# Four-direction selective state-space scan followed by attention and spectral layers

A Trainium2 kernel in raw Bass, and a series of changes to it. Each change is traced through the code, then its result is given.

For each batch, `scans` walks four directions of eight chunks of 512 tokens, and each chunk has sixteen state steps `n`. The tensor engine transposes the scaled input into `p_drive`, the scalar engine computes `decay`, and the vector engine runs `tensor_tensor_scan` into one of four rotating `state` slots, twice per step for the two channel halves. Gpsimd multiplies each slot by `c_wide` into `read` and copies the slot's last scanned column into `carry[:, n, :]`, from which the next chunk of the same direction starts. The engines are ordered by counting semaphores that begin at `START` and whose thresholds use `c.g` (chunks before this one) and `c.q` (steps before this chunk). Normalisation, attention and a spectral convolution follow in later functions.

## The inputs

The reference program's inputs, by name, type and shape:

~~~text
x: float32 [2, 64, 64, 128]
L0_conv_W_in: float32 [512, 128]
L0_conv_conv_w: float32 [256, 1, 3, 3]
L0_conv_conv_b: float32 [256]
L0_conv_x_proj_w: float32 [4, 40, 256]
L0_conv_dt_proj_w: float32 [4, 256, 8]
L0_conv_dt_proj_b: float32 [4, 256]
L0_conv_A_logs: float32 [1024, 16]
L0_conv_Ds: float32 [1024]
L0_conv_ln_w: float32 [256]
L0_conv_ln_b: float32 [256]
L0_conv_W_out: float32 [128, 256]
L1_attn_W: float32 [384, 128]
L1_attn_b: float32 [384]
L1_ffn_sigma: float32 [16]
L1_ffn_phi: float32 [4096, 16]
L1_ffn_M_u: float32 [4, 3, 128, 128]
L1_ffn_M_phi_plus: float32 [4, 16, 128, 128]
L1_ffn_M_phi_minus: float32 [4, 16, 128, 128]
L1_ffn_log_weights: float32 [4]
L1_ffn_gumbel: float32 [4]
~~~

## The kernel

This version passes the check below. Parts that the changes do not touch are left out, as marked.

~~~python
from contextlib import ExitStack
import concourse.bass as bass
import numpy as np
from concourse import mybir
fp32 = mybir.dt.float32
fp32r = mybir.dt.float32r
ALU = mybir.AluOpType
ACT = mybir.ActivationFunctionType
ds = bass.ds
P = 128
NB, H, W, C = 2, 64, 64, 128
T = H * W
DI = 256
DT2 = DI // P
NK, NS, NR = 4, 16, 8
WIN = 16
L = 512
NCH = T // L
START = 16
B_ROW, C_ROW = 32, 64
def scan_order(view, order, group, half):
    if order == 0:
        v = view[:, ds(group * 1024, 1024)].rearrange("p (w i j) -> p i w j", w=4, i=WIN)
        return v[:, half * 8:half * 8 + 8]
    v = view.rearrange("p (w x) -> p w x", w=4)[:, :, ds(group * 256, 256)]
    v = v.rearrange("p w (j i) -> p i w j", j=WIN)
    return v[:, half * 8:half * 8 + 8]
def start_counts(nc, semaphores):
    with nc.Block() as block:
        @block.sync
        def _(sp):
            for x in semaphores:
                for one in x if isinstance(x, list) else [x]:
                    sp.sem_inc(one, START)
def constants(nc, m, io):
    with ExitStack() as ctx:
        sb = lambda n, s, d=fp32: ctx.enter_context(nc.sbuf_tensor(n, s, d))
        sem = lambda n: ctx.enter_context(nc.semaphore(n))
# ... lines 39 to 45 left out
        ps = [ctx.enter_context(nc.psum_tensor(f"wps{i}", [P, 512], fp32)) for i in range(8)]
# ... lines 47 to 67 left out
        def _(sp):
            with nc.allow_non_contiguous_dma(reason="small vectors, one value a channel"):
                for dst, src in loads:
                    sp.dma_start(dst, src).then_inc(loaded, 16)
# ... lines 72 to 90 left out
        def _(act):
            act.wait_ge(loaded, 16 * len(loads))
            act.activation(m.a_neg[:, :, :], m.a_neg[:, :, :], ACT.Exp).then_inc(neg_a, 1)
        @block.vector
        def _(dve):
# ... lines 96 to 111 left out
            def out_of(dst, src, after):
                nonlocal done
                dve.wait_ge(multiplied, after)
                dve.tensor_copy(dst, src).then_inc(copied, 1)
                done += 1
# ... lines 117 to 124 left out
            for i in range(NK * DT2):
                src = ps[i // 4][:, (i % 4) * 40:(i % 4) * 40 + 40]
                out_of(m.xproj[:, i, 0:NR], src[:, 0:NR], 5)
                for kind, row in ((0, B_ROW), (1, C_ROW)):
                    out_of(m.xproj[:, i, row:row + NS], src[:, NR + NS * kind:NR + NS * kind + NS], 5)
            for i in range(2):
                out_of(m.w_dt[0:NR, 4 * i:4 * i + 4, :], ps[2 + i][0:NR, :].rearrange("p (a b) -> p a b", b=P), 6)
# ... lines 132 to 158 left out
def convolution(nc, m, io, b):
    with ExitStack() as ctx:
        sb = lambda n, s, d=fp32: ctx.enter_context(nc.sbuf_tensor(n, s, d))
# ... lines 162 to 169 left out
        pt = [ctx.enter_context(nc.psum_tensor(f"pt{i}", [P, L], fp32)) for i in range(2)]
        pg = ctx.enter_context(nc.psum_tensor("pg", [P, L], fp32))
        pc = [ctx.enter_context(nc.psum_tensor(f"pc{i}", [P, L], fp32)) for i in range(2)]
        pz = [ctx.enter_context(nc.psum_tensor(f"pz{i}", [P, L], fp32)) for i in range(2)]
        block = ctx.enter_context(nc.Block())
        NG = H // WIN
        @block.sync
        def _(sp):
            x_b = io["x"][ds(b, 1), :, :].rearrange("b (t p) c -> p (b t) c", p=P)
            for i in range(4):
                sp.dma_start(x_tok[:, 8 * i:8 * i + 8, :], x_b[:, 8 * i:8 * i + 8, :]).then_inc(s["x_in"][i], 16)
            with sp.Fori(0, NG) as g:
                for half in range(2):
                    sp.wait_ge(s["gated"], START + b * 17 + g * 4 + (2 * half + 3))
                    sp.dma_start(m.gate_dram[ds(b, 1), :, :, ds(g * 1024 + half * L, L)].rearrange("b p t l -> (b p) t l"),
                                 gate[:, half, :, :]).then_inc(s["gate_out"][half], 16)
        @block.gpsimd
        def _(pool):
            for half in range(2):
                pool.wait_ge(s["gate_out"][half], START + b * 64 + 64)
# ... lines 190 to 260 left out
SCAN_SEMAPHORES = [
    "projected", "xd_kept", "c_stored", "c_ready", "c_in0", "c_in1", "b_turned", "b_kept", "step_mm", "step_abs", "step_exp",
    "step_ln", "step", "step_u", "x_turned", "x_kept", "scaled", "driven", "decay", "scanned", "carried", "read_out",
    "summed", "y_kept", "y_turned", "y_added", "y_begun",
]
def scan_semaphores(nc, ctx):
    return {n: ctx.enter_context(nc.semaphore("s_" + n)) for n in SCAN_SEMAPHORES}
class Chunk:
    def __init__(self, b, k, i, place, parity, first=False, last=False):
        self.k, self.parity, self.first, self.last = k, parity, first, last
        self.g = b * (NK * NCH) + (i + k * NCH)
        self.q = b * (NK * NCH * NS) + (i * NS + k * NCH * NS)
        self.start = place == 0
        self.backward = k >= 2
        self.at = (i * -L + (NCH - 1) * L) if self.backward else i * L
def chunk_stream(eng, b, body):
    for k in range(NK):
        after = Chunk(b, k + 1, 0, 0, 0) if k + 1 < NK else None
        head = Chunk(b, k, 0, 0, 0, first=k == 0)
        tail = Chunk(b, k, NCH - 1, NCH - 1, 1, last=k == NK - 1)
        body(head, Chunk(b, k, 1, 1, 1))
        with eng.Fori(0, (NCH - 2) // 2) as j:
            odd, even = (Chunk(b, k, j * 2 + 1, 1, 1), Chunk(b, k, j * 2 + 2, 2, 0))
            body(odd, even)
            body(even, Chunk(b, k, j * 2 + 3, 3, 1))
        body(tail, after)
def scans(nc, m, b):
    s = m.sem_b
    with ExitStack() as ctx:
        sb = lambda n, sh, d=fp32: ctx.enter_context(nc.sbuf_tensor(n, sh, d))
        ps = lambda n, sh: ctx.enter_context(nc.psum_tensor(n, sh, fp32))
        NB4 = L // P
        xd = sb("xd", [P, L])
        b_tok = sb("b_tok", [P, 2, NB4, NS])
        c_wide = sb("c_wide", [P, 2, 4, L])
        step = sb("step", [P, 2, DT2, L])
# ... lines 297 to 299 left out
        decay = sb("decay", [P, 2, DT2, L])
        state = sb("state", [P, 4, DT2, L])
        read = sb("read", [P, 4, DT2, L])
        carry = sb("carry", [P, NS, DT2])
        p_prep = ps("p_prep", [P, L])
        p_b = ps("p_b", [P, L])
# ... lines 306 to 311 left out
        def u_of(c):
            return (m.s1 if c.k % 2 == 0 else m.s2)[:, :, ds(c.at, L)]
        def flip(ap, c):
            return ap[:, ::-1] if c.backward else ap
        def following(c, nxt, n):
            return (c, n) if n < NS else (nxt, n - NS)
        @block.sync
        def _(sp):
            def store_c(c):
                sp.wait_ge(s["xd_kept"], START + c.g + 1)
                sp.dma_start(m.c_dram[c.parity], xd[C_ROW:C_ROW + NS, :]).then_inc(s["c_stored"], 16)
                sp.wait_ge(s["c_stored"], START + c.g * 16 + 16)
                sp.sem_inc(s["c_ready"], 1)
            def widen_c(c, group):
                if not (c.first and group < 2):
                    sp.wait_ge(s["read_out"], START + c.q + (4 * group - 4))
                rows = m.c_dram[c.parity, 4 * group:4 * group + 4, :].rearrange("n l -> (n l)").partition_broadcast(P)
                sp.dma_start(c_wide[:, group % 2, :, :].rearrange("p n l -> p (n l)"), rows).then_inc(
                    s[f"c_in{group % 2}"], 16)
            def body(c, nxt):
                if c.first:
                    store_c(c)
                    widen_c(c, 0)
                    widen_c(c, 1)
                widen_c(c, 2)
                widen_c(c, 3)
                if nxt:
                    store_c(nxt)
                    widen_c(nxt, 0)
                    widen_c(nxt, 1)
            chunk_stream(sp, b, body)
        @block.tensor
        def _(pe):
            def project(c):
                pe.wait_ge(s["x_kept"], START + c.g * 2)
                for t in range(DT2):
                    last = pe.matmul(p_prep[:, :], m.xproj[:, DT2 * c.k + t, :], u_of(c)[:, t, :],
                                     start=t == 0, stop=t == DT2 - 1)
                last.then_inc(s["projected"], 1)
            def turn_b(c):
                pe.wait_ge(s["xd_kept"], START + c.g + 1)
                pe.wait_ge(s["b_kept"], START + c.g)
                pe.wait_ge(s["y_added"], START + (c.g * 2 + -2))
                for i in range(NB4):
                    last = pe.transpose(p_b[:, i * P:i * P + P], xd[:, i * P:i * P + P], m.ident[:, :])
                last.then_inc(s["b_turned"], 1)
            def step_product(c, t):
                if t == 0:
                    pe.wait_ge(s["xd_kept"], START + c.g + 1)
                else:
                    pe.wait_ge(s["step_abs"], START + c.g * 2 + 1)
                pe.matmul(p_prep[:, :], m.w_dt[0:NR, DT2 * c.k + t, :], xd[0:NR, :], start=True,
                          stop=True).then_inc(s["step_mm"], 1)
            def turn_x(c, half):
                if half == 0:
                    pe.wait_ge(s["step_u"], START + c.g + 1)
                else:
                    pe.wait_ge(s["x_kept"], START + c.g * 2 + 1)
                for i in range(2):
                    for t in range(DT2):
                        at = (2 * half + i) * P
                        last = pe.transpose(p_prep[:, i * DI + t * P:i * DI + t * P + P], step_u[:, t, at:at + P],
                                            m.ident[:, :])
                last.then_inc(s["x_turned"], 1)
            def drive(c, n):
                pe.wait_ge(s["scaled"], START + c.q + (n + 1))
                for t in range(DT2):
                    if not (c.first and n < 2):
                        pe.wait_ge(s["scanned"], START + c.q * 2 + (2 * n - 4 + t + 1))
                    for i in range(NB4):
                        last = pe.transpose(p_drive[:, n % 2, t, i * P:i * P + P], scaled[:, n % 2, i, t * P:t * P + P],
                                            m.ident[:, :])
                    last.then_inc(s["driven"], 1)
            def sum_y(c, n):
                if n == 0:
                    pe.wait_ge(s["y_kept"], START + c.g)
                pe.wait_ge(s["read_out"], START + c.q + (n + 1))
                for i in range(NB4):
                    for t in range(DT2):
                        last = pe.matmul(p_y[:, i, t * P:t * P + P], read[:, n % 4, t, i * P:i * P + P], m.ident[:, :],
                                         start=n == 0 and i % 2 == 0 and t == 0, stop=n == NS - 1, is_transpose=True,
                                         skip_group_check=True)
                last.then_inc(s["summed"], 1)
            def turn_y(c, t):
                if t == 0:
                    pe.wait_ge(s["y_kept"], START + c.g + 1)
                    pe.wait_ge(s["b_kept"], START + c.g + (1 if c.last else 2))
                else:
                    pe.wait_ge(s["y_added"], START + c.g * 2 + 1)
                for i in range(NB4):
                    last = pe.transpose(p_b[:, i * P:i * P + P], y_tok[:, i, t * P:t * P + P], m.ident[:, :])
                last.then_inc(s["y_turned"], 1)
            def body(c, nxt):
                if c.first:
                    project(c)
                    turn_b(c)
                    step_product(c, 0)
                    step_product(c, 1)
                    turn_x(c, 0)
                    turn_x(c, 1)
                    drive(c, 0)
                    drive(c, 1)
                for n in range(NS):
                    if not c.first and n in (3, 4):
                        turn_y(Before(c), n - 3)
                    if nxt:
                        if n == 0:
                            project(nxt)
                        if n in (4, 6):
                            step_product(nxt, n // 6)
                        if n == 7:
                            turn_b(nxt)
                        if n in (12, 13):
                            turn_x(nxt, n - 12)
                    of, at = following(c, nxt, n + 2)
                    if of:
                        drive(of, at)
                    if n >= 2:
                        sum_y(c, n - 2)
                    elif not c.first:
                        sum_y(Before(c), NS + n - 2)
                if c.last:
                    sum_y(c, NS - 2)
                    sum_y(c, NS - 1)
                    turn_y(c, 0)
                    turn_y(c, 1)
            chunk_stream(pe, b, body)
        @block.scalar
        def _(act):
            def keep_projection(c):
                act.wait_ge(s["projected"], START + c.g + 1)
                act.wait_ge(s["step_mm"], START + c.g * 2)
                act.wait_ge(s["b_turned"], START + c.g)
                act.wait_ge(s["c_stored"], START + c.g * 16)
                act.copy(xd[:, :], p_prep[:, :]).then_inc(s["xd_kept"], 1)
            def keep_b(c):
                act.wait_ge(s["b_turned"], START + c.g + 1)
                rows = p_b[:, :].rearrange("p (i r) -> p i r", r=P)[:, :, B_ROW:B_ROW + NS]
                act.copy(b_tok[:, c.parity, :, :], rows).then_inc(s["b_kept"], 1)
            def step_bias(c, t):
                act.wait_ge(s["step_mm"], START + c.g * 2 + (t + 1))
                act.wait_ge(s["x_turned"], START + c.g * 2)
                act.wait_ge(s["y_turned"], START + (c.g * 2 + -2))
                bias = m.dt_b[:, DT2 * c.k + t:DT2 * c.k + t + 1]
                act.activation(softplus[:, t, :], p_prep[:, :], ACT.Abs, bias=bias)
                act.activation(step[:, c.parity, t, :], p_prep[:, :], ACT.Relu, bias=bias).then_inc(s["step_abs"], 1)
            def step_exp(c):
                act.wait_ge(s["step_abs"], START + c.g * 2 + 2)
                act.activation(softplus[:, :, :], softplus[:, :, :], ACT.Exp, scale=-1.0).then_inc(s["step_exp"], 1)
            def step_ln(c):
                act.wait_ge(s["step_exp"], START + c.g + 1)
                act.activation(softplus[:, :, :], softplus[:, :, :], ACT.Ln, bias=1.0).then_inc(s["step_ln"], 1)
            def times_b(c, n):
                if n == 0:
                    act.wait_ge(s["b_kept"], START + c.g + 1)
                    act.wait_ge(s["x_kept"], START + c.g * 2 + 2)
                if not (c.first and n < 2):
                    act.wait_ge(s["driven"], START + c.q * 2 + (2 * n - 2))
                for i in range(NB4):
                    last = act.activation(scaled[:, n % 2, i, :], xu_tok[:, c.parity, i, :], ACT.Copy,
                                          scale=b_tok[:, c.parity, i, n:n + 1])
                last.then_inc(s["scaled"], 1)
            def decays(c, n, t):
                if n == 0:
                    act.wait_ge(s["step"], START + c.g + 1)
                if not (c.first and n < 2):
                    act.wait_ge(s["scanned"], START + c.q * 2 + (2 * n - 4 + t + 1))
                act.activation(decay[:, n % 2, t, :], step[:, c.parity, t, :], ACT.Exp,
                               scale=m.a_neg[:, DT2 * c.k + t, n:n + 1]).then_inc(s["decay"], 1)
            preparation = {1: keep_projection, 5: lambda c: step_bias(c, 0), 7: lambda c: step_bias(c, 1),
                           8: step_exp, 9: step_ln, 10: keep_b}
            def body(c, nxt):
                if c.first:
                    keep_projection(c)
                    keep_b(c)
                    step_bias(c, 0)
                    step_bias(c, 1)
                    step_exp(c)
                    step_ln(c)
                    for n in range(2):
                        times_b(c, n)
                    for n in range(2):
                        decays(c, n, 0)
                        decays(c, n, 1)
                    times_b(c, 2)
                for n in range(NS):
                    of, at = following(c, nxt, n + 2)
                    if of:
                        decays(of, at, 0)
                    of, at = following(c, nxt, n + 3)
                    if of:
                        times_b(of, at)
                    of, at = following(c, nxt, n + 2)
                    if of:
                        decays(of, at, 1)
                    if nxt and n in preparation:
                        preparation[n](nxt)
            chunk_stream(act, b, body)
        @block.gpsimd
        def _(pool):
            def step_times_u(c):
                pool.wait_ge(s["step"], START + c.g + 1)
                pool.tensor_tensor(step_u, step[:, c.parity, :, :], u_of(c), ALU.mult).then_inc(s["step_u"], 1)
            def times_c(c, n):
                pool.wait_ge(s["scanned"], START + c.q * 2 + (2 * n + 2))
                if n % 4 == 0:
                    pool.wait_ge(s[f"c_in{n // 4 % 2}"], START + c.g * 32 + (16 * (n // 8) + 16))
                if not (c.first and n < 4):
                    pool.wait_ge(s["summed"], START + c.q + (n - 3))
                wide = c_wide[:, n // 4 % 2, n % 4, :].unsqueeze(1).broadcast_to([P, DT2, L])
                pool.tensor_tensor(read[:, n % 4, :, :], state[:, n % 4, :, :], wide,
                                   ALU.mult).then_inc(s["read_out"], 1)
                end = 0 if c.backward else L - 1
                pool.tensor_copy(carry[:, n, :], state[:, n % 4, :, end]).then_inc(s["carried"], 1)
            def body(c, nxt):
                if c.first:
                    step_times_u(c)
                for n in range(NS):
                    times_c(c, n)
                    if nxt and n == 10:
                        step_times_u(nxt)
            chunk_stream(pool, b, body)
        @block.vector
        def _(dve):
            def begin_y():
                for t in range(DT2):
                    dve.tensor_scalar(m.y[:, t, :], m.s1[:, t, :], m.d_skip[:, 8 + t:9 + t], None,
                                      ALU.mult).then_inc(s["y_begun"], 1)
                dve.wait_ge(s["y_begun"], START + b * 4 + 2)
                for t in range(DT2):
                    y = m.y[:, t, :].rearrange("p (h w) -> p w h", w=W)
                    dve.scalar_tensor_tensor(y, m.s2[:, t, :].rearrange("p (w h) -> p w h", h=H),
                                             m.d_skip[:, 10 + t:11 + t], y, ALU.mult,
                                             ALU.add).then_inc(s["y_begun"], 1)
                dve.wait_ge(s["y_begun"], START + b * 4 + 4)
            def finish_step(c):
                dve.wait_ge(s["step_ln"], START + c.g + 1)
                dve.tensor_tensor(step[:, c.parity, :, :], step[:, c.parity, :, :], softplus,
                                  ALU.add).then_inc(s["step"], 1)
            def keep_x(c, half):
                dve.wait_ge(s["x_turned"], START + c.g * 2 + (half + 1))
                if not c.first:
                    dve.wait_ge(s["scaled"], START + c.q + -NS)
                dve.tensor_copy(xu_tok[:, c.parity, 2 * half:2 * half + 2, :],
                                p_prep[:, :].rearrange("p (i d) -> p i d", d=DI)).then_inc(s["x_kept"], 1)
            def scan(c, n, t):
                dve.wait_ge(s["driven"], START + c.q * 2 + (2 * n + t + 1))
                dve.wait_ge(s["decay"], START + c.q * 2 + (2 * n + t + 1))
                if t == 0:
                    if not (c.first and n < 4):
                        dve.wait_ge(s["read_out"], START + c.q + (n - 3))
                        dve.wait_ge(s["carried"], START + c.q + (n - 3))
                dve.tensor_tensor_scan(flip(state[:, n % 4, t, :], c), flip(decay[:, n % 2, t, :], c),
                                       flip(p_drive[:, n % 2, t, :], c), 0.0 if c.start else carry[:, n, t:t + 1],
                                       ALU.mult, ALU.add).then_inc(s["scanned"], 1)
            def keep_y(c):
                dve.wait_ge(s["summed"], START + c.q + NS)
                dve.wait_ge(s["x_turned"], START + c.g * 2 + (2 if c.last else 4))
                dve.tensor_copy(y_tok, p_y[:, :, :]).then_inc(s["y_kept"], 1)
            def add_y(c, t):
                dve.wait_ge(s["y_turned"], START + c.g * 2 + (t + 1))
                dve.wait_ge(s["y_added"], START + c.g * 2 + t)
                if c.k % 2 == 0:
                    y, p = m.y[:, t, ds(c.at, L)], p_b[:, :]
                else:
                    column = (c.at // W)
                    y = m.y[:, t, :].rearrange("p (h w) -> p w h", w=W)[:, ds(column, L // H), :]
                    p = p_b[:, :].rearrange("p (w h) -> p w h", h=H)
                dve.tensor_tensor(y, y, p, ALU.add).then_inc(s["y_added"], 1)
            def body(c, nxt):
                if c.first:
                    begin_y()
                    finish_step(c)
                    keep_x(c, 0)
                    keep_x(c, 1)
                for n in range(NS):
                    scan(c, n, 0)
                    if n == 2 and not c.first:
                        keep_y(Before(c))
                    if n in (4, 5) and not c.first:
                        add_y(Before(c), n - 4)
                    if nxt and n == 10:
                        finish_step(nxt)
                    if nxt and n in (12, 13):
                        keep_x(nxt, n - 12)
                    scan(c, n, 1)
                if c.last:
                    keep_y(c)
                    add_y(c, 0)
                    add_y(c, 1)
            chunk_stream(dve, b, body)
class Before:
    def __init__(self, c):
        self.g, self.q, self.first = c.g + -1, c.q + -NS, False
        self.last = False
        self.k = c.k - 1 if c.start else c.k
        self.backward = self.k >= 2
        if c.start:
            self.at = 0 if self.backward else (NCH - 1) * L
        else:
            self.at = c.at + (L if self.backward else -L)
OUT_SEMAPHORES = [
    "mean", "centred", "squared", "variance", "deviation", "inverse", "scaled", "affine", "gated", "product",
    "added", "in0", "in1", "out0", "out1",
]
def out_semaphores(nc, ctx):
    return {n: ctx.enter_context(nc.semaphore("o_" + n)) for n in OUT_SEMAPHORES}
def norm_and_project(nc, m, io, b):
    s = m.sem_c
    with ExitStack() as ctx:
        sb = lambda n, sh, d=fp32: ctx.enter_context(nc.sbuf_tensor(n, sh, d))
        ps = lambda n, sh: ctx.enter_context(nc.psum_tensor(n, sh, fp32))
        gate = sb("gate_in", [P, 2, DT2, L])
        x_in = sb("x_in", [P, 2, 4, C])
        centred = sb("centred", [P, 2, DT2, L])
        work = sb("work", [P, 2, DT2, L])
        inv = sb("inv", [P, 2, L])
        t_out = sb("t_out", [P, 2, 4, C])
        p_mean = ps("p_mean", [P, 2, L])
        p_var = ps("p_var", [P, 2, L])
        p_out = ps("p_out", [P, 2, 4, C])
        block = ctx.enter_context(nc.Block())
        N2 = NCH // 2
        def tokens(dram, j, par):
            return dram[ds(b, 1), ds(j * 2 * L + par * L, L), :].rearrange("b (t p) c -> p (b t) c", p=P)
        @block.sync
        def _(sp):
            with sp.Fori(0, N2) as j:
                for par in range(2):
                    sp.wait_ge(s["added"], START + b * NCH + j * 2)
                    sp.dma_start(gate[:, par, :, :],
                                 m.gate_dram[ds(b, 1), :, :, ds(j * 2 * L + par * L, L)].rearrange("b p t l -> (b p) t l")
                                 ).then_inc(s[f"in{par}"], 16)
                    sp.dma_start(x_in[:, par, :, :], tokens(io["x"], j, par)).then_inc(s[f"in{par}"], 16)
                for par in range(2):
                    sp.wait_ge(s["added"], START + b * NCH + (j * 2 + (par + 1)))
                    sp.dma_start(tokens(m.t_dram, j, par), t_out[:, par, :, :]).then_inc(s[f"out{par}"], 16)
        @block.tensor
        def _(pe):
            with pe.Fori(0, N2) as j:
                n0 = b * NCH + j * 2
                for par in range(2):
                    pe.wait_ge(s["centred"], START + n0)
                    for t in range(DT2):
                        last = pe.matmul(p_mean[:, par, :], m.mean256[:, :], m.y[:, t, ds(j * 2 * L + par * L, L)],
                                         start=t == 0, stop=t == DT2 - 1)
                    last.then_inc(s["mean"], 1)
                for par in range(2):
                    pe.wait_ge(s["squared"], START + n0 + (par + 1))
                    for t in range(DT2):
                        last = pe.matmul(p_var[:, par, :], m.mean256[:, :], work[:, par, t, :],
                                         start=t == 0, stop=t == DT2 - 1)
                    last.then_inc(s["variance"], 1)
                for par in range(2):
                    pe.wait_ge(s["gated"], START + n0 + (par + 1))
                    for i in range(4):
                        for t in range(DT2):
                            last = pe.matmul(p_out[:, par, i, :], work[:, par, t, i * P:i * P + P], m.w_o[:, t, :],
                                             start=t == 0, stop=t == DT2 - 1)
                    last.then_inc(s["product"], 1)
        @block.scalar
        def _(act):
            with act.Fori(0, N2) as j:
                n0 = b * NCH + j * 2
                for par in range(2):
                    act.wait_ge(s["centred"], START + n0 + (par + 1))
                    act.wait_ge(s["product"], START + n0)
                    act.activation(work[:, par, :, :], centred[:, par, :, :], ACT.Square).then_inc(s["squared"], 1)
                for par in range(2):
                    act.wait_ge(s["variance"], START + n0 + (par + 1))
                    act.activation(inv[:, par, :], p_var[:, par, :], ACT.Sqrt,
                                   bias=m.eps[:, 0:1]).then_inc(s["deviation"], 1)
                for par in range(2):
                    act.wait_ge(s["scaled"], START + n0 + (par + 1))
                    for t in range(DT2):
                        last = act.activation(work[:, par, t, :], centred[:, par, t, :], ACT.Identity,
                                              bias=m.ln_b[:, t:t + 1], scale=m.ln_w[:, t:t + 1])
                    last.then_inc(s["affine"], 1)
        @block.gpsimd
        def _(pool):
            with pool.Fori(0, N2) as j:
                n0 = b * NCH + j * 2
                for par in range(2):
                    pool.wait_ge(s["affine"], START + n0 + (par + 1))
                    pool.wait_ge(s[f"in{par}"], START + b * (32 * N2) + (j * 32 + 32))
                    pool.tensor_tensor(work[:, par, :, :], work[:, par, :, :], gate[:, par, :, :],
                                       ALU.mult).then_inc(s["gated"], 1)
            for par in range(2):
                pool.wait_ge(s[f"out{par}"], START + (b + 1) * (16 * N2))
# ... lines 701 to 723 left out
def attention(nc, m, t_out_dram):
    NBLK = T // L
    with ExitStack() as ctx:
        sb = lambda n, sh, d=fp32: ctx.enter_context(nc.sbuf_tensor(n, sh, d))
        ps = lambda n, sh: ctx.enter_context(nc.psum_tensor(n, sh, fp32))
        sem = lambda n: ctx.enter_context(nc.semaphore("t_" + n))
# ... lines 730 to 767 left out
        def _(pe):
            with pe.Fori(0, NBLK) as j:
# ... lines 770 to 775 left out
                for w in range(2):
                    for b in range(NB):
                        if w == 0:
                            pe.wait_ge(s["n_ch"], START + j * NB + (b + 1))
                            pe.wait_ge(s["k"], START + j * NB)
                        else:
                            pe.wait_ge(s["qk_max"], START + j * (NB * 2) + (b + 1))
                        pe.matmul(pq[b][:, :], m.w_attn[:, w, :], n_ch[:, b, :], start=True,
# ... lines 784 to 794 left out
                for i in range(4):
                    for b in range(NB):
                        n = j * (NB * 4) + (NB * i + b)
                        cut = slice(i * P, i * P + P)
                        pe.wait_ge(s["kv"], START + n + (1 - NB) if i else j * (NB * 4))
                        pe.matmul(psc[b][:, 0:P], qk[:, b, 1, cut], qk[:, b, 0, cut], start=True,
                                  stop=True).then_inc(s["score_mm"], 1)
# ... lines 802 to 804 left out
                    for b in range(NB):
                        n = j * (NB * 4) + (NB * i + b)
                        cut = slice(i * P, i * P + P)
                        pe.wait_ge(s["res"], START + n + (1 - NB) if i else j * (NB * 4))
                        pe.matmul(pn[b][:, 0:C + 2], qk[:, b, 0, cut], kv[:, b, :], start=True, stop=False)
                        pe.wait_ge(s["score"], START + n + 1)
# ... lines 811 to 831 left out
        def _(pool):
            pool.memset(v_one[:, :, :, C:C + 1], 1.0).then_inc(s["one"], 1)
            pool.memset(v_one[:, :, :, C + 1:C + 2], 0.0).then_inc(s["one"], 1)
            pool.memset(kv[:, :, :], 0.0).then_inc(s["one"], 1)
# ... lines 836 to 897 left out
KF, LAGS, FRACS = 16, 3, 4
HALF = T // 2
PAD = P
TARGETS = [(1536, 512, 1), (1024, 512, 1), (512, 512, 2), (256, 256, 3), (0, 256, 4)]
def filters_and_weights(nc, m, io):
    with ExitStack() as ctx:
        sb = lambda n, sh, d=fp32: ctx.enter_context(nc.sbuf_tensor(n, sh, d))
        sem = lambda n: ctx.enter_context(nc.semaphore("f_" + n))
# ... lines 906 to 913 left out
        pt = [ctx.enter_context(nc.psum_tensor(f"fpt{i}", [KF, 512], fp32)) for i in range(8)]
# ... lines 915 to 930 left out
        def _(pe):
            pe.wait_ge(loaded, 64)
            for r in range(32):
                last = pe.transpose(pt[r // 4][:, (r % 4) * P:(r % 4) * P + P], phi[:, r, :], m.ident[:, :])
                if r % 4 == 3:
                    last.then_inc(turned, 1)
        @block.scalar
        def _(act):
            act.wait_ge(soft, 3)
            act.activation(wk[:, 1, :], wk[:, 0, :], ACT.Exp, bias=wk[:, 7, 1:2]).then_inc(root, 1)
            act.wait_ge(loaded, 64)
            act.activation(sig[:, :], sig[:, :], ACT.Sqrt).then_inc(root, 1)
            act.wait_ge(root, 2)
            act.activation(sig[:, :], sig[:, :], ACT.Sqrt).then_inc(root, 1)
        @block.vector
        def _(dve):
            n = [0]
            def then(ins):
                n[0] += 1
                ins.then_inc(soft, 1)
                dve.wait_ge(soft, n[0])
            X = mybir.AxisListType.X
# ... lines 953 to 982 left out
def sources(nc, m):
    NT = T // P
    with ExitStack() as ctx:
        sb = lambda n, sh, d=fp32: ctx.enter_context(nc.sbuf_tensor(n, sh, d))
        sem = lambda n: ctx.enter_context(nc.semaphore("u_" + n))
# ... lines 988 to 991 left out
        pt = [ctx.enter_context(nc.psum_tensor(f"upt{i}", [P, 512], fp32)) for i in range(4)]
# ... lines 993 to 997 left out
        def _(sp):
            for b in range(NB):
                if b:
                    sp.wait_ge(low, b)
                    sp.wait_ge(turned, 8 * b)
                sp.dma_start(u[:, :, :].rearrange("p (j two) c -> p j two c", two=2),
                             m.t2_dram[b].rearrange("(j p two) c -> p j two c", two=2, p=P)).then_inc(loaded, 16)
        @block.scalar
        def _(act):
            for b in range(NB):
                act.wait_ge(agg, NT * (b + 1))
                act.activation(rstd[:, :], mv[:, :, 1], ACT.Sqrt, bias=m.eps[:, 0:1]).then_inc(dev, 1)
                for i in range(8):
                    act.wait_ge(turned, 8 * b + i + 1)
                    dst = m.u_t[:, b, :, 1 + 256 * i:1 + 256 * i + 256].rearrange("c two (j t) -> c j two t", j=2)
                    act.copy(dst, pt[i % 4][:, :].rearrange("c (j two t) -> c j two t", two=2, j=2)).then_inc(kept, 1)
# ... lines 1014 to 1035 left out
        def _(pe):
            for b in range(NB):
                for i in range(8):
                    pe.wait_ge(normed, NT * b + 4 * i + 4)
                    if 8 * b + i >= 4:
                        pe.wait_ge(kept, 8 * b + i - 3)
                    for r in range(4):
                        last = pe.transpose(pt[i % 4][:, r * P:r * P + P], u[:, 4 * i + r, :], m.ident[:, :])
                    last.then_inc(turned, 1)
def spectral(nc, m, io, out):
    with ExitStack() as keep:
        sbk = lambda n, sh, d=fp32: keep.enter_context(nc.sbuf_tensor(n, sh, d))
        m.frac_w = sbk("frac_w", [P, FRACS])
        m.frac_filter = sbk("frac_filter", [P, FRACS, KF])
        m.taps_dram = nc.dram_tensor("taps_scratch", [2, KF, 2, PAD + HALF], fp32, kind="Internal").ap()
# ... lines 1051 to 1055 left out
        with ExitStack() as ctx:
            sb = lambda n, sh, d=fp32: ctx.enter_context(nc.sbuf_tensor(n, sh, d))
            sem = lambda n: ctx.enter_context(nc.semaphore("c_" + n))
# ... lines 1059 to 1068 left out
            p_conv = [ctx.enter_context(nc.psum_tensor(f"p_conv{i}", [P, L], fp32)) for i in range(4)]
            p_mix = [ctx.enter_context(nc.psum_tensor(f"p_mix{i}", [P, L], fp32)) for i in range(4)]
# ... lines 1071 to 1077 left out
            NT = len(TARGETS)
            reach = [r for _, _, r in TARGETS]
            updates = [n for n in range(NT) if n == 0 or reach[n] != reach[n - 1]]
            def out_tokens(dram, b, par, t0, size):
                return dram[b].rearrange("(t p two) c -> p t two c", two=2, p=P)[:, t0 // P:(t0 + size) // P, par, :]
            @block.sync
            def _(sp):
                for n, (t0, size, _) in enumerate(TARGETS):
                    with sp.Fori(0, KF) as k:
                        for kind in range(2):
                            sp.wait_ge(s[f"conv{kind}"], START + k * 4 + 4 * KF * n)
                            for part in range(2):
                                width = t0 + size + kind
                                src = m.taps_dram[part][ds(k, 1), kind, :].rearrange("k x -> (k x)")
                                src = shifted_rows(src, HALF - (t0 + size), width)
                                sp.dma_start(shifted[kind][part][:, 0:width].bitcast(fp32), src).then_inc(s[f"z{kind}"], 16)
            @block.scalar
            def _(act):
                for i in range(FRACS):
# ... lines 1097 to 1101 left out
                    for n, (t0, size, r) in enumerate(TARGETS):
                        if r != i + 1:
                            continue
                        with act.Fori(0, KF) as k:
                            for g in range(8):
                                act.wait_ge(s[f"conv{g // 4}"], START + k * 4 + (4 * KF * n + g % 4 + 1))
                                of, count = ("mixed1", 0) if g == 0 else (f"mixed{(g - 1) // 4}", (g - 1) % 4 + 1)
                                act.wait_ge(s[of], START + k * 4 + (4 * KF * n + count))
                                act.copy(filtered[:, g % 4, 0:size], p_conv[g % 4][:, 0:size]).then_inc(s["filtered"], 1)
# ... lines 1111 to 1124 left out
            def _(pool):
                for n in range(NT):
                    pool.wait_ge(s["mixing"], START + reach[n])
                    with pool.Fori(0, KF) as k:
                        for kind in range(2):
                            pool.wait_ge(s[f"mixed{kind}"], START + k * 4 + 4 * KF * n)
                            pool.tensor_copy(mix_now[:, kind, :], mixing[:, kind, ds(k, 1), :].rearrange("p k e -> p (k e)")
                                             ).then_inc(s[f"mix_now{kind}"], 1)
# ... lines 1133 to 1168 left out
            def _(pe):
                for n, (t0, size, r) in enumerate(TARGETS):
# ... lines 1171 to 1179 left out
                    with pe.Fori(0, KF) as k:
                        def mix(g):
                            kind, (b, par) = g // 4, groups[g % 4]
                            pe.wait_ge(s["filtered"], START + k * 8 + (8 * KF * n + g + 1))
                            if g % 4 == 0:
                                pe.wait_ge(s[f"mix_now{kind}"], START + k + (KF * n + 1))
                            last = pe.matmul(p_mix[g % 4][:, 0:size], mix_now[:, kind, :], filtered[:, g % 4, 0:size],
                                             start=False, stop=True, skip_group_check=True)
                            last.then_inc(s[f"mixed{kind}"], 1)
                        for g in range(8):
# ... lines 1190 to 1194 left out
                            source = par ^ kind
                            shift = -1 if kind and not par else 0
                            blocks = range((t0 + size) // P)
                            for jb in blocks:
# ... lines 1199 to 1210 left out
                    for g in range(4):
# ... lines 1212 to 1215 left out
                        last.then_inc(s["out_t"], 1)
def shifted_rows(row, first, width):
    return bass.AP(tensor=row.tensor, offset=row.offset + first, ap=[[1, P], [1, width]])
class Memory:
    pass
INPUTS = {
# ... lines 1222 to 1228 left out
def program(nc, io, out):
# ... lines 1230 to 1232 left out
    with ExitStack() as ctx:
        sb = lambda n, s, d=fp32: ctx.enter_context(nc.sbuf_tensor(n, s, d))
        sem = lambda n: ctx.enter_context(nc.semaphore(n))
        m.gate_dram = nc.dram_tensor("gate_scratch", [NB, P, DT2, T], fp32, kind="Internal").ap()
        m.t_dram = nc.dram_tensor("token_scratch", [NB, T, C], fp32, kind="Internal").ap()
        m.t2_dram = nc.dram_tensor("attended_scratch", [NB, T, C], fp32, kind="Internal").ap()
        m.c_dram = nc.dram_tensor("c_scratch", [2, NS, L], fp32, kind="Internal").ap()
# ... lines 1240 to 1246 left out
        with ExitStack() as layer0:
            sb0 = lambda n, s, d=fp32: layer0.enter_context(nc.sbuf_tensor(n, s, d))
# ... lines 1249 to 1256 left out
            m.dt_b = sb0("dt_b", [P, NK * DT2])
            m.a_neg = sb0("a_neg", [P, NK * DT2, NS])
            m.d_skip = sb0("d_skip", [P, 12])
            m.ln_w = sb0("ln_w", [P, DT2])
# ... lines 1261 to 1266 left out
            m.sem_a = {n: layer0.enter_context(nc.semaphore("a_" + n)) for n in names}
            m.sem_a["x_in"] = [layer0.enter_context(nc.semaphore(f"a_x_in{i}")) for i in range(4)]
            m.sem_a["gate_out"] = [layer0.enter_context(nc.semaphore(f"a_gate_out{i}")) for i in range(2)]
# ... lines 1270 to 1272 left out
            with nc.Fori(0, NB) as b:
                convolution(nc, m, io, b)
                with nc.sbuf_tensor("y", [P, DT2, T], fp32) as y:
# ... lines 1276 to 1280 left out
def kernel(**inputs):
# ... lines 1282 to 1285 left out
    for name, key in INPUTS.items():
        a = np.ascontiguousarray(inputs[key])
        arrays[f"in_{name}"] = a
        io[name] = nc.dram_tensor(f"in_{name}", a.shape, mybir.dt.from_np(a.dtype), kind="ExternalInput").ap()
    out = nc.dram_tensor("out", [NB, T, C], fp32, kind="ExternalOutput").ap()
# ... lines 1291 to 1294 left out
~~~

## The check

Each version is built for the chip and then run in the instruction-level simulator with its race detector on. The run must end, and the outputs must be finite and agree with the reference within bounds. A version can fail by a data race (a PSUM bank conflict among them), a semaphore race, a deadlock, NaN or inf, wrong values, a read of memory that it has not written, or a refusal by the build. The simulator fills memory that was never written with NaN and refuses most reads of bytes that still belong to an earlier tile.

## Change 1, to the kernel above

This one passes the check and is taken as given; a later change starts from it.

~~~diff
--- before.py
+++ after.py
@@ -564,6 +564,10 @@
                 dve.tensor_tensor_scan(flip(state[:, n % 4, t, :], c), flip(decay[:, n % 2, t, :], c),
                                        flip(p_drive[:, n % 2, t, :], c), 0.0 if c.start else carry[:, n, t:t + 1],
                                        ALU.mult, ALU.add).then_inc(s["scanned"], 1)
+            def carry_on(c, n):
+                dve.wait_ge(s["scanned"], START + c.q * 2 + (2 * n + 2))
+                end = 0 if c.backward else L - 1
+                dve.tensor_copy(carry[:, n, :], state[:, n % 4, :, end]).then_inc(s["carried"], 1)
             def keep_y(c):
                 dve.wait_ge(s["summed"], START + c.q + NS)
                 dve.wait_ge(s["x_turned"], START + c.g * 2 + (2 if c.last else 4))
~~~

## Change 2, on top of change 1

~~~diff
--- before.py
+++ after.py
@@ -521,8 +521,6 @@
                 wide = c_wide[:, n // 4 % 2, n % 4, :].unsqueeze(1).broadcast_to([P, DT2, L])
                 pool.tensor_tensor(read[:, n % 4, :, :], state[:, n % 4, :, :], wide,
                                    ALU.mult).then_inc(s["read_out"], 1)
-                end = 0 if c.backward else L - 1
-                pool.tensor_copy(carry[:, n, :], state[:, n % 4, :, end]).then_inc(s["carried"], 1)
             def body(c, nxt):
                 if c.first:
                     step_times_u(c)
@@ -560,7 +558,8 @@
                 if t == 0:
                     if not (c.first and n < 4):
                         dve.wait_ge(s["read_out"], START + c.q + (n - 3))
-                        dve.wait_ge(s["carried"], START + c.q + (n - 3))
+                    if not c.start:
+                        dve.wait_ge(s["carried"], START + c.q + (n + 1 - NS))
                 dve.tensor_tensor_scan(flip(state[:, n % 4, t, :], c), flip(decay[:, n % 2, t, :], c),
                                        flip(p_drive[:, n % 2, t, :], c), 0.0 if c.start else carry[:, n, t:t + 1],
                                        ALU.mult, ALU.add).then_inc(s["scanned"], 1)
@@ -590,6 +589,10 @@
                     keep_x(c, 1)
                 for n in range(NS):
                     scan(c, n, 0)
+                    if n:
+                        carry_on(c, n - 1)
+                    elif not c.first:
+                        carry_on(Before(c), NS - 1)
                     if n == 2 and not c.first:
                         keep_y(Before(c))
                     if n in (4, 5) and not c.first:
@@ -600,6 +603,7 @@
                         keep_x(nxt, n - 12)
                     scan(c, n, 1)
                 if c.last:
+                    carry_on(c, NS - 1)
                     keep_y(c)
                     add_y(c, 0)
                     add_y(c, 1)
~~~

The copy from `state` to `carry` moves from `times_c` on gpsimd to `carry_on` on the vector engine, and `scan` waits on `carried` for the previous chunk's copy, only when `c.start` is false. Two things are to be checked: whether `carry_on` reads a finished `state` column at the right end across chunk boundaries, and whether its read is ordered before `scan` rewrites that `state` slot.

`carry_on(c, n)` waits for `scanned` at `START + c.q * 2 + (2 * n + 2)`, raised by `scan(c, n, 1)`, so both channel halves are complete when it reads. For `n` below 15 it is issued after `scan(c, n + 1, 0)`, behind everything it waits for. At `n == 0` the call is `carry_on(Before(c), NS - 1)`, with `q` lowered by 16 and, when `c.start`, `k` lowered by one. At the head of direction 2 it therefore reads column 511, the end of forward direction 1.

`carry_on(c, 0)` reads slot 0, which `scan(c, 4, 0)` rewrites. Between them `carry_on(c, 2)` waits for `scan(c, 2, 1)`, issued after `carry_on(c, 0)`; the Trainium skill (PSUM — Partial Sum Buffer) states that VectorE's queue is strict FIFO. The `read_out` wait still covers gpsimd's multiply.

The value is ordered too. `START + c.q + (n + 1 - NS)` counts the same `n` one chunk earlier, a copy issued one step after its scan. Each batch issues 32 × 15 + 31 + 1 = 512 copies, matching `c.q`. A `c.start` chunk passes 0.0.

Verdict: it passes the check.

Result: the version passed the check.

## Change 3, on top of change 2

~~~diff
--- before.py
+++ after.py
@@ -558,8 +558,7 @@
                 if t == 0:
                     if not (c.first and n < 4):
                         dve.wait_ge(s["read_out"], START + c.q + (n - 3))
-                    if not c.start:
-                        dve.wait_ge(s["carried"], START + c.q + (n + 1 - NS))
+                        dve.wait_ge(s["carried"], START + c.q + (n - 3))
                 dve.tensor_tensor_scan(flip(state[:, n % 4, t, :], c), flip(decay[:, n % 2, t, :], c),
                                        flip(p_drive[:, n % 2, t, :], c), 0.0 if c.start else carry[:, n, t:t + 1],
                                        ALU.mult, ALU.add).then_inc(s["scanned"], 1)
~~~

The wait on `carried` in `scan` returns to the threshold `n - 3`, under the same condition as the `read_out` wait, while `carry_on` on the vector engine still does the copy. Two things are to be checked: whether every `carried` count awaited comes from a `carry_on` issued earlier in the vector stream, and whether that count covers both the `carry[:, n]` read and the `state` slot rewritten.

`carry_on(c, n - 1)` is issued after `scan(c, n, 0)`, so the copies through step `n - 2` stand ahead of that scan on the vector queue, `c.q + n - 1` in all. The wait asks for `c.q + (n - 3)`, two fewer. At `n == 0` of a later chunk `c.q - 1` are ahead and `c.q - 3` are awaited. In the first chunk waiting begins at `n == 4` with `START + c.q + 1`, which `carry_on(c, 0)` supplies after `scan(c, 1, 0)`. A batch issues 32 × 15 + 31 + 1 = 512 copies, as `c.q` assumes. No scan waits for a copy behind it.

Above `START`, only `carry_on` raises `carried`, in step order, and the Trainium skill (TensorE: Matmul & The Clock Gate) calls the vector queue strict FIFO. The awaited count thus means the copies through step `n - 4`, the previous user of slot `n % 4`, are complete; `read_out` at the same number covers gpsimd's multiply. The value in `carry[:, n]` is copy number `c.q + n - 15`, twelve below the threshold. The exempt steps, `c.first and n < 4`, pass 0.0 and have no earlier step of the batch in their slots.

Verdict: it passes the check.

Result: the version passed the check.

## Change 4, to the kernel above

~~~diff
--- before.py
+++ after.py
@@ -560,7 +560,8 @@
                 if t == 0:
                     if not (c.first and n < 4):
                         dve.wait_ge(s["read_out"], START + c.q + (n - 3))
-                        dve.wait_ge(s["carried"], START + c.q + (n - 3))
+                    if not c.start:
+                        dve.wait_ge(s["carried"], START + c.q + (n + 1 - NS))
                 dve.tensor_tensor_scan(flip(state[:, n % 4, t, :], c), flip(decay[:, n % 2, t, :], c),
                                        flip(p_drive[:, n % 2, t, :], c), 0.0 if c.start else carry[:, n, t:t + 1],
                                        ALU.mult, ALU.add).then_inc(s["scanned"], 1)
~~~

In `scan`, the wait on `carried` now asks for the copy of the same `n` in the previous chunk and is skipped when `c.start` is true; gpsimd still does the copy. Two things are to be checked: whether the remaining waits order the `tensor_copy` read of `state[:, n % 4]` before `scan` rewrites that slot, and whether the new threshold covers the `carry[:, n]` that `scan` reads.

`times_c` issues `pool.tensor_tensor`, which reads `state[:, n % 4, :, :]` and raises `read_out`, and then `pool.tensor_copy`, which reads a column of the same slot and raises `carried`. In the first chunk `c.start` is true, so `scan` does not wait on `carried`. `scan(c, 4, 0)` rewrites slot 0 when `driven` and `decay` reach `START + c.q * 2 + 9` and `read_out` reaches `START + c.q + 1`.

At step 4 `drive` waits on `scaled` and `scanned`, and `decays` on `scanned`; neither waits on `carried`. The `read_out` count is the completion of step 0's multiply. The Trainium skill (GPSIMD Engine Reference) states that completion gates what waits on that instruction's own semaphore; it covers nothing about the copy behind. The read of `state[:, 0, :, 511]` is unordered with the rewrite, a data race on `state`, and `carry[:, 0]` can take step 4's value.

For the value that `scan` reads, `START + c.q + (n + 1 - NS)` does count the same `n` one chunk earlier. It lies twelve below `c.q + (n - 3)`, the count of the copy from the rewritten slot, so in later chunks this wait does not protect the slot either.

Verdict: it fails with a data race.

Result: the version failed with a data race.

~~~text
RaceCondition: Single-core race (core 0)
WRITE(state) without proper synchronization with prior op READ(state) which is Pool instruction #17, but this WRITE is only synchronized with Pool instructions through #16.
Prior Instruction I-13688 :  PL TensorCopy out=[dt.float32@carry_set:[[32, 128], [1, 2]]] in=[dt.float32@state_set+511:[[4096, 128], [512, 2]]]  update:S[s_carried]++1
Current Instruction I-16270 : DVE TensorScalarPtr wait:S[s_read_out]>=R[DVE_tmp_16267] out=[dt.float32@state_set:[[4096, 128], [1, 512]]] in=[dt.float32@decay_set:[[2048, 128], [1, 512]], 0, dt.float32@p_drive_set:[[2048, 128], [1, 512]]] op0=AluOpType.mult reverse0=False op1=AluOpType.add reverse1=False apply_transpose=False is_tensor_scalar_addr=False is_scalar_tensor_tensor=True is_tensor_tensor_scan=True negate_second_output=False  update:S[s_scanned]++1
~~~
